# A change to a kernel

A Trainium2 kernel in raw Bass. Each change is traced through the code before it is run; then its result is given, and at the end why.

## The kernel

This version passes the check below. Parts that the changes do not touch are left out, as marked.

~~~python
import concourse.bass as bass
from concourse import mybir
from contextlib import ExitStack
def binary_conv_then_gated_ssm_block(
    nc: bass.Bass,
    x_d: bass.AP,
    conv_k_d: bass.AP,
    w1_d: bass.AP,
    w2_d: bass.AP,
    lsa_d: bass.AP,
    A_d: bass.AP,
    d_w_d: bass.AP,
# ... lines 13 to 20 left out
):
# ... lines 22 to 27 left out
    P = 128
    NB, H, W, C = x_d.shape
    HW = H * W
    NJ = C // P
    GS = C // 32
    RS = 16
    NS = H // RS
    SP = RS * W
    NT = SP // P
    TG = NT // 2
    TP = TG * P
    RT = TP // W
# ... lines 40 to 46 left out
    KS, PAD = 7, 3
# ... lines 48 to 57 left out
    assert HB * 2 == TP and NT % 2 == 0 and NB % GI == 0
    x1_d = nc.dram_tensor("x1_scratch", (NB, NJ, P, HW), fp32, kind="Internal").ap()
# ... lines 60 to 65 left out
    with ctx:
        def sb(name, shape, dt=fp32):
            return ctx.enter_context(nc.sbuf_tensor(name, shape, dt))
# ... lines 69 to 73 left out
        last_unit = sb("last_unit", [P, NJ, 2, TP])
# ... lines 75 to 77 left out
        xm = [stage[:, 3 * SP + b * TP:3 * SP + (b + 1) * TP] for b in range(2)]
        xc = [sb(f"xc{b}", [P, NJ, SP]) for b in range(2)]
        xg = [xc[b // 2][:, :, :].rearrange("p j n -> p (j n)")[:, b % 2 * SP:(b % 2 + 1) * SP].rearrange(
# ... lines 81 to 88 left out
        SQ = TP // 4
        srow = [hsum[:, SP // 2 + b * 2 * SQ:SP // 2 + (b + 1) * 2 * SQ].rearrange("p (a n) -> p a n", a=2)
                for b in range(2)]
        scratch = sb("scratch", [P, 4 * TP], fp16)
        packed, low_p = ([scratch[:, (2 * k + b) * TP:(2 * k + b + 1) * TP] for b in range(2)] for k in range(2))
# ... lines 94 to 99 left out
        over_c = sb("over_c", [P, 32])
        topsum_p = sb("topsum_p", [P, NJ, NS])
        picked = sb("picked", [12, 4 * P], bf16)
        w1 = sb("w1", [P, NJ, NRED])
        w2 = sb("w2", [NRED, C])
        xsum_p = sb("xsum_p", [P, NJ, 2 * NS])
        xsum_2 = sb("xsum_2", [P, 2, NJ])
        mean64 = sb("mean64", [P, NJ])
        x1max_p = sb("x1max_p", [P, NJ, 2 * NS])
        x1sq_p = sb("x1sq_p", [P, NJ, NS])
        xsum = sb("xsum", [P, 2, NJ])
        mean0 = sb("mean0", [P, 2, NJ])
        nmean0 = sb("nmean0", [P, 2, NJ])
        st = sb("st", [P, 16, NJ])
# ... lines 114 to 121 stand in the diff
        pmax_rows = sb("pmax_rows", [2 * NS * TG, P])
        gammas = sb("gammas", [P, NJ])
        betas = sb("betas", [P, NJ])
        psum = pb("psum", [P, 8 * 512])
        bank = [psum[:, b * 1024:(b + 1) * 1024] for b in range(4)]
        turn = bank[0:2]
        tile_ps = bank[2]
        max_ps = [bank[3][:, 0:512], bank[3][:, 512:1024]]
        grp_ps = tile_ps[:, 1008:1008 + NJ]
        st_ps = tile_ps[:, 1000:1000 + 2 * NJ]
        hid_ps = tile_ps[0:NRED, 960:962]
        gate_ps = tile_ps[:, 980:980 + NJ]
        x_strips = x_d.rearrange("b h w c -> b (h w) c")
        out_strips = out_d.rearrange("b h w c -> b (h w) c")
        def strip(t, j, s):
            return t[:, j, s * SP:(s + 1) * SP]
        NU = H2 // RT
        assert NU == NS and NTILE == 4 * NU and NU >= 4
        def unit_px(u, part):
            p0 = part * H2 * W + u * TP
            return p0, p0 + TP
        def beside(i, u):
            return u == NU - 1 and (NB - 1 - i) % 2 == 1
# ... lines 145 to 149 left out
        def unit(i, j, u):
            if beside(i, u):
                return last_unit[:, j, :, :]
            return xt[:, j, :].rearrange("p (a n) -> p a n", a=2)[:, :, u * TP:(u + 1) * TP]
        def banks(t, n):
            return t.rearrange("p (b n) -> p b n", n=512)[:, :, 0:n]
        class Steps:
            def __init__(self, eng, done, base):
                self.eng, self.done, self.base, self.n = eng, done, base, 0
            def __call__(self, ins):
                ins.then_inc(self.done, 1)
# ... lines 161 to 173 left out
        bands_out = sem("bands_out")
# ... lines 175 to 193 left out
        stored = [[sem(f"stored{u}_{j}") for j in range(NJ)] for u in range(NU)]
# ... lines 195 to 207 left out
        g_in = [sem(f"g_in{b}") for b in range(4)]
        gated = sem("gated")
        maxed = sem("maxed")
        sum_out = [sem(f"sum_out{b}") for b in range(2)]
        max_turned = sem("max_turned")
        reduced = sem("reduced")
        summed = sem("summed")
        averaged = sem("averaged")
        rows_turned = sem("rows_turned")
        rows_made = sem("rows_made")
        feats_out = sem("feats_out")
        SIGN_STEPS = 2 * NJ + NJ * NU
        ST1, ST2, ST3, ST5, ST6 = 7, 6, 8, 1, 6
        ST_STEPS = ST1 + ST2 + ST3 + ST5 + ST6
# ... lines 222 to 228 stand in the diff
        def pair(k):
            return (k - 2) % NP
        rows_ps = max_ps[1][0:2 * NS * TG, 384:384 + P]
        def turned_ps(n):
            return turn[1] if n >= NTILE - 4 and n % 2 else tile_ps
        first_ring = (tile_ps, turn[0], turn[1])
        def turns(b, ring, n):
            return (n + ring - 1 - b) // ring
        with nc.Block() as block:
            @block.sync
            def _(sp):
                def load_x(i, k):
                    p = pair(k)
                    p0, p1 = unit_px(p // 2, p % 2)
                    sp.dma_start(xin[k % 3], x_strips[i, p0:p1, :].rearrange("(p t) c -> p t c", t=TG)
                                 ).then_inc(x_in[k % 3], 16)
                def load_next_x(i, k):
# ... lines 246 to 257 stand in the diff
                                 unit(i, j, u)).then_inc(stored[u][j], 16)
                def sums_out(i, s):
                    sp.wait_ge(averaged, i * NP + 2 * s + 2)
                    sp.dma_start(feat_d[0, (i + 1) % NB, s * SP:(s + 1) * SP].rearrange("(a q n) -> q a n", a=2, q=4),
                                 srow[s % 2][0:P:32, :, :]).then_inc(sum_out[s % 2], 16)
                def max_out(i):
                    sp.wait_ge(rows_made, i + 1)
                    sp.dma_start(feat_d[1, (i + 1) % NB, :].rearrange("(b p) -> b p", p=P), pmax_rows[:, :]
                                 ).then_inc(feats_out, 16)
                for dst, src in ((kraw, conv_k_d), (w1, w1_d), (w2, w2_d), (gammas, gamma_d), (betas, beta_d)):
                    sp.dma_start(dst[:], src).then_inc(params_in, 16)
                for p in range(3):
                    load_x(0, p)
                sp.dma_start(lsa[:, :], lsa_d.broadcast_to([H, KS * KS * 2])).then_inc(lsa_in, 16)
                for p in range(3, NP):
                    load_next_x(0, p)
                for src, col in ((A_d[0, :], 0), (B_w_d[:, 0], 1), (B_b_d, 2), (C_w_d[:, 0], 3), (C_b_d, 4)):
                    for i in range(GI):
                        sp.dma_start(scol[i:P:GI, col:col + 1],
                                     src.rearrange("(n o) -> n o", o=1)).then_inc(p2_params, 16)
                for src, col in ((d_w_d[0, :], 0), (d_b_d, 1)):
                    sp.dma_start(dcol[:, col:col + 1],
                                 src.rearrange("(n o) -> n o", o=1).broadcast_to([P, 1])).then_inc(p2_params, 16)
# ... lines 281 to 324 stand in the diff
                max_out(NB - 1)
                for u in range(NU):
                    for j in range(NJ):
                        sp.wait_ge(stored[u][j], 16 * NB)
                sp.wait_ge(feats_out, 16 * NB + 1)
                for b in range(2):
                    sp.wait_ge(sum_out[b], NB * 16 * turns(b, 2, NS) + 1)
            @block.gpsimd
            def _(pool):
                steps = Steps(pool, consts_made, 0)
                steps(nc.gpsimd.memset(ident[:, :], 0.0))
                steps(nc.gpsimd.affine_select(out=ident[:, :], in_=ident[:, :], compare_op=ALU.not_equal, fill=1.0,
                                              base=0, pattern=[[-1, P]], channel_multiplier=1))
                steps(nc.gpsimd.memset(groups[:, :], 1.0))
# ... lines 339 to 357 left out
            def _(act):
# ... lines 359 to 361 left out
                def evacuate(i, n):
                    u, part, j = tile(n)
                    ago = 2 if u == NU - 1 else 1
                    if i >= ago:
                        act.wait_ge(stored[u][j], (i - ago + 1) * 16)
                        act.wait_ge(squared, (i - ago) * NP + NJ * u + j + 1)
                    act.wait_ge(turned, i * NTILE + n + 1)
                    dst = unit_part(i, j, u, part).rearrange("c (p t) -> c p t", t=TG)
                    src = (turned_ps(n) if i else first_ring[n % 3])[:, 0:TP].rearrange("c (t p) -> c p t", t=TG)
                    nc.scalar.activation(dst, src, ACT.Identity, scale=PACK if part else 1.0,
                                         accum_out=xsum_p[:, j, 2 * u + part:2 * u + part + 1]).then_inc(evacuated, 1)
                def pack(i, k, first):
                    u, j = divmod(k, NJ)
                    act.wait_ge(convolved, i * (NU * NJ) + k + 1)
                    if not (first and k < 2):
                        act.wait_ge(added, i * NTILE + 2 * k - 2)
                    nc.scalar.activation(packed[k % 2].rearrange("p (b n) -> p b n", b=2),
                                         banks(turn[k % 2], HB), ACT.Identity, bias=border[:, j:j + 1],
                                         accum_out=packsum_p[:, j, u:u + 1]).then_inc(unpack_in, 1)
                def square(i, u, j, first):
                    act.wait_ge(added, i * NTILE + 4 * u + 2 * j + 2)
                    if not (first and u == 0 and j == 0):
                        act.wait_ge(squared, i * (NU * NJ) + u * NJ + j)
                    nc.scalar.activation(squares.rearrange("p (a n) -> p a n", a=2), unit(i, j, u),
                                         ACT.Square, bias=nmean0[:, i % 2, j:j + 1],
                                         accum_out=x1sq_p[:, j, u:u + 1]).then_inc(squared, 1)
                def inverse_deviation(i):
                    act.wait_ge(var_made, i + 1)
                    nc.scalar.activation(st[:, 6, :], st[:, 5, :], ACT.Ln).then_inc(ln_made, 1)
                    act.wait_ge(ln_made, i + 1)
                    nc.scalar.activation(st[:, 7, :], st[:, 6, :], ACT.Exp, scale=-0.5).then_inc(rstd_made, 1)
                def hidden(i):
                    act.wait_ge(hid_made, i + 1)
                    nc.scalar.activation(hid2[:, :], hid_ps, ACT.Relu, accum_out=hid[:, 0:1]).then_inc(hid_in, 1)
                def gate_exp(i):
# ... lines 397 to 414 stand in the diff
                    act.wait_ge(feats_out, i * 16 + 1)
                    nc.scalar.activation(pmax_rows[:, :], rows_ps, ACT.Identity).then_inc(rows_made, 1)
                def average(i, c):
                    s, b = c // 2, c // 2 % 2
                    act.wait_ge(summed, i * NP + c + 1)
                    if c % 2 == 0:
                        act.wait_ge(sum_out[b], i * (16 * turns(b, 2, NS)) + 16 * (s // 2) + 1)
                    nc.scalar.activation(srow[b][:, c % 2, :], sum_ps(c), ACT.Identity).then_inc(averaged, 1)
                for n in range(NTILE):
                    evacuate(0, n)
                def image(i):
                    first, more, channels = i == 0, i + 1 < NB, i >= 1
                    for h in range(NP):
                        u, j = divmod(h, NJ)
# ... lines 429 to 444 stand in the diff
                        if u >= 1:
# ... lines 446 to 483 stand in the diff
            def _(dve):
                dve.wait_ge(params_in, 80)
                dve.wait_ge(consts_made, 11)
                steps = Steps(dve, taps_made, 0)
                steps(nc.vector.tensor_scalar(kval[:, :, :], kraw[:, :, :], 0.0, 4.0, ALU.is_ge, ALU.mult))
                steps(nc.vector.tensor_scalar(kval[:, :, :], kval[:, :, :], -2.0, None, ALU.add))
                steps(nc.vector.tensor_reduce(border[:, :], kval[:, :, :], AX, ALU.add))
                steps(nc.vector.tensor_scalar(border[:, :], border[:, :], -HALF, None, ALU.mult))
                for j in range(NJ):
                    for t in range(9):
                        steps(nc.vector.tensor_scalar(taps[:, j, t, :], ident[:, :], kval[:, j, t:t + 1], None, ALU.mult))
                dve.wait_ge(lsa_in, 16)
                dve.wait_ge(p2_consts, 2)
                for dh in range(KS):
                    for m in range(2 * KS):
                        dw, k = divmod(m, 2)
                        n, at = dh * 2 * KS + m, (dh * KS + dw) * 2 + k
                        if dh == 0:
                            ins = nc.vector.tensor_scalar(bands0[:, dw, k, :], shifts[:, 0:H], lsa[:, at:at + 1],
                                                          None, ALU.mult)
                        else:
                            dve.wait_ge(band_steps, n - 2 * KS + 1)
                            ins = nc.vector.scalar_tensor_tensor(
                                bands0[:, dw, k, :], shifts[:, dh:dh + H], lsa[:, at:at + 1], bands0[:, dw, k, :],
                                ALU.mult, ALU.add)
                        ins.then_inc(band_steps, 1)
# ... lines 510 to 526 left out
                def make_signs(i, u, j):
                    mean = mean0[:, i % 2, j:j + 1]
                    base = i * SIGN_STEPS + (2 * NJ + NJ * u + j if u else 3 * j)
                    if u == 0:
                        row = signs[:, j, 0:1, 1:1 + W]
                        compare(row, x_rows(i, j, NU - 1, 0, RT - 1, RT), mean, ALU.mult, PACK).then_inc(sign_steps, 1)
# ... lines 533 to 544 left out
                def add_convolution(i, u, j):
                    k = 2 * u + j
                    b = k % 2
                    base = i * (2 * NU * NJ) + 2 * k
                    dve.wait_ge(unpack_in, i * (NU * NJ) + k + 1)
# ... lines 550 to 554 left out
                    for part, conv in ((1, low_p[b]), (0, packed[b])):
                        hold(dve, unpack_steps, base + 2 - part)
                        px = unit_part(i, j, u, part)
                        nc.vector.tensor_tensor_reduce(
                            out=px, in0=conv, in1=px, scale=1.0 / PACK if part else 1.0, scalar=-3.0e38,
                            op0=ALU.add, op1=ALU.max,
                            accum_out=x1max_p[:, j, 2 * u + part:2 * u + part + 1]).then_inc(added, 1)
                m1, e2, d, var, rs, t, xmean = (st[:, k, :] for k in (2, 3, 4, 5, 7, 8, 10))
                def image_sums(i):
                    steps = Steps(dve, st_steps, i * ST_STEPS)
                    dve.wait_ge(added, i * NTILE + NTILE)
                    steps(nc.vector.tensor_reduce(st[:, 9, :], x1max_p[:, :, :], AX, ALU.max))
                    steps(nc.vector.tensor_reduce(t, packsum_p[:, :, :], AX, ALU.add))
                    steps(nc.vector.scalar_tensor_tensor(t, t, 1.0 / PACK, xsum[:, i % 2, :], ALU.mult, ALU.add))
                    dve.wait_ge(unpack_steps, i * (2 * NU * NJ) + 2 * NU * NJ)
# ... lines 570 to 577 stand in the diff
                    assert steps.n == ST1
                def image_variance(i):
                    steps = Steps(dve, st_steps, i * ST_STEPS + ST1)
                    dve.wait_ge(st_made, i + 1)
                    steps(nc.vector.tensor_scalar(m1, st_ps[:, 0:NJ], 1.0 / (GS * HW), None, ALU.mult))
                    steps(nc.vector.tensor_scalar(e2, st_ps[:, NJ:2 * NJ], 1.0 / (GS * HW), None, ALU.mult))
                    steps(nc.vector.tensor_tensor(d, m1, xmean, ALU.subtract))
                    steps(nc.vector.tensor_tensor(d, d, d, ALU.mult))
                    steps(nc.vector.tensor_tensor(var, e2, d, ALU.subtract))
                    steps(nc.vector.tensor_scalar(var, var, 0.0, EPS, ALU.max, ALU.add))
                    dve.sem_inc(var_made, 1)
                    assert steps.n == ST2
                def attention_inputs(i):
                    steps = Steps(dve, st_steps, i * ST_STEPS + ST1 + ST2)
                    dve.wait_ge(rstd_made, i + 1)
                    steps(nc.vector.tensor_tensor(t, var, rs, ALU.mult))
                    steps(nc.vector.tensor_tensor(t, t, rs, ALU.mult))
                    steps(nc.vector.tensor_scalar(t, t, -0.5, 1.5, ALU.mult, ALU.add))
                    steps(nc.vector.tensor_tensor(rs, rs, t, ALU.mult))
                    steps(nc.vector.scalar_tensor_tensor(t, st[:, 0, :], 1.0 / HW, m1, ALU.mult, ALU.subtract))
                    steps(nc.vector.tensor_tensor(fc_in[:, :, 0], t, rs, ALU.mult))
                    steps(nc.vector.tensor_tensor(t, st[:, 9, :], m1, ALU.subtract))
                    steps(nc.vector.tensor_tensor(fc_in[:, :, 1], t, rs, ALU.mult))
                    dve.sem_inc(fc_in_made, 1)
                    assert steps.n == ST3
                def gate_argument(i):
                    steps = Steps(dve, st_steps, i * ST_STEPS + ST1 + ST2 + ST3)
                    dve.wait_ge(gate_made, i + 1)
                    steps(nc.vector.tensor_scalar(st[:, 11, :], gate_ps, -1.0, 80.0, ALU.mult, ALU.min))
                    dve.sem_inc(gexp_in, 1)
                    assert steps.n == ST5
                def image_gate(i):
                    steps = Steps(dve, st_steps, i * ST_STEPS + ST1 + ST2 + ST3 + ST5)
# ... lines 611 to 628 stand in the diff
                        if i >= 1:
                            dve.wait_ge(rows_turned, i)
                    for q in range(2):
                        t0, t1 = 4 * q, min(4 * q + 4, TG)
                        dve.wait_ge(max_turned, i * NRED_STEPS + 2 * c + q + 1)
                        nc.vector.tensor_reduce(pmax[:, c * TG + t0:c * TG + t1],
                                                max_ps[q][:, 0:(t1 - t0) * P].rearrange("p (t c) -> p t c", c=P),
                                                AX, ALU.max).then_inc(reduced, 1)
                sums_of_x(0)
                mean_of_x(0)
                for h in range(4):
                    make_signs(0, h // 2, h % 2)
                def image(i):
                    more, channels = i + 1 < NB, i >= 1
                    for h in range(NP):
# ... lines 644 to 663 stand in the diff
                        mean_of_x(i + 1)
                        make_signs(i + 1, 0, 0)
                    image_sums(i)
                    if more:
# ... lines 668 to 688 stand in the diff
                    reduce_blocks(NB - 1, c)
            @block.tensor
            def _(pe):
                pe.wait_ge(consts_made, 11)
                def turn_tile(i, n):
                    u, part, j = tile(n)
                    k = (2 * u + part + 2) % NP
                    b = k % 3
                    if j == 0:
                        pe.wait_ge(x_in[b], i * (16 * turns(b, 3, NP)) + 16 * (k // 3 + 1))
                    if i == 0:
                        if n >= 3:
                            pe.wait_ge(evacuated, n - 2)
                    elif n > NTILE - 4:
# ... lines 703 to 705 left out
                    ring = turned_ps(n) if i else first_ring[n % 3]
                    for t in range(TG):
                        ins = nc.tensor.transpose(ring[:, t * P:(t + 1) * P],
                                                  xin[b][:, t, j * P:(j + 1) * P], ident[:, :])
                    ins.then_inc(turned, 1)
# ... lines 711 to 713 left out
                def stat_sums(i):
                    pe.wait_ge(sums_made, i + 1)
                    nc.tensor.matmul(st_ps, groups[:, :], st[:, 0:2, :].rearrange("p a j -> p (a j)"),
                                     start=True, stop=True).then_inc(st_made, 1)
                def hidden(i):
                    pe.wait_ge(fc_in_made, i + 1)
                    for j in range(NJ):
                        ins = nc.tensor.matmul(hid_ps, w1[:, j, :], fc_in[:, j, :], start=j == 0, stop=j == NJ - 1)
                    ins.then_inc(hid_made, 1)
                def gate(i):
                    pe.wait_ge(hid_in, i + 1)
                    for j in range(NJ):
                        ins = nc.tensor.matmul(gate_ps[:, j:j + 1], w2[:, j * P:(j + 1) * P], hid[:, :],
                                               start=True, stop=True)
                    ins.then_inc(gate_made, 1)
                def channel_sums(i, c):
                    pe.wait_ge(gated, i * NP + c + 1)
# ... lines 731 to 744 stand in the diff
                            ins = nc.tensor.transpose(max_ps[q][:, (t - 4 * q) * P:(t - 4 * q + 1) * P],
                                                      xm[c % 2][:, t * P:(t + 1) * P],
                                                      ident[:, :])
                        ins.then_inc(max_turned, 1)
                for n in range(NTILE):
                    turn_tile(0, n)
                group_sums(0)
                pe.wait_ge(taps_made, 4 + 9 * NJ)
                def max_rows(i):
# ... lines 754 to 760 stand in the diff
                    first, more, channels = i == 0, i + 1 < NB, i >= 1
                    for h in range(NP):
                        u, j = divmod(h, NJ)
                        n = 2 * (h - 2)
# ... lines 765 to 777 stand in the diff
                                turn_tile(i + 1, n)
                            dh, dw = divmod(t, 3)
                            for b in range(2):
                                r = u * RT + b * (RT // 2) + dh
                                moving = signs[:, j, r:r + RT // 2, dw:dw + W]
# ... lines 783 to 805 stand in the diff
                        if more:
                            turn_tile(i + 1, NTILE - 4 + n)
                    if channels or more:
# ... lines 809 to 834 stand in the diff
        assert NQ * 4 <= 4 * SP and NQ <= SP
        m_px, z_px, e_px, u_px = (stage[:, k * NQ:(k + 1) * NQ] for k in range(4))
        l_px = hsum[:, 0:NQ]
        R = GI * NST
        KR = 2 * GI
        hs = [stage[0:R, k * TC:(k + 1) * TC] for k in range(2)]
        ND = 4
        yrow = [stage[:, 5 * TC + k * YW:5 * TC + (k + 1) * YW] for k in range(2)]
        xcf = [xc[k][:, :, :].rearrange("p j n -> p (j n)") for k in range(2)]
        NROW = 3
        rows = [stage[:, (2 + k) * TC:(3 + k) * TC] for k in range(NROW)]
        assert 5 * TC + 2 * YW + NB * W <= 4 * SP
        decay = [xcf[k // 3][0:R, k % 3 * TC:(k % 3 + 1) * TC] for k in range(ND)]
        w_dx, w_y = xcf[1][:, TC:TC + KR], xcf[1][:, TC + 16:TC + 16 + 32]
# ... lines 849 to 896 left out
        IB = max(1, 512 // W)
# ... lines 898 to 910 left out
        def load_slot(sp, arrived, i, place, s):
            sp.dma_start(slots[s], x1_d[i, :, :, s * SP:(s + 1) * SP].rearrange("j c n -> c j n")
# ... lines 913 to 940 left out
        with nc.Block() as block:
            @block.sync
            def _(sp):
# ... lines 944 to 967 left out
                def load_y(k):
                    done = (k + 1) * NCG
                    for b in range(2):
                        sp.wait_ge(y_out[b], 16 * turns(b, 2, done))
# ... lines 972 to 1018 left out
                def step(it, more):
                    for n in range(NN):
                        if n < NS or more:
# ... lines 1022 to 1032 left out
            def _(act):
                act.wait_ge(sel_turned, 1)
                nc.scalar.activation(sel_dx, sel_ps[0:KR, 0:R], ACT.Identity).then_inc(sel_made, 1)
# ... lines 1036 to 1042 left out
                for b in range(NSB):
                    k = min(IB, NB - b * IB)
                    ins = nc.scalar.activation(s_out[:, b * IB * W:(b * IB + k) * W],
                                               s_bank[b // 2][0:H, (b % 2) * 512:(b % 2) * 512 + k * W],
                                               ACT.Sigmoid)
                ins.then_inc(s_sig, 1)
                def make_decay(n):
                    w = chunks[n][3]
                    act.wait_ge(spread_in[n % ND], 16 * (n // ND + 1))
                    nc.scalar.activation(decay[n % ND][:, 0:w], decay[n % ND][:, 0:w], ACT.Exp,
                                         scale=scol[0:R, 0:1]).then_inc(decay_made, 1)
                def evac_y(n):
# ... lines 1055 to 1057 left out
                    nc.scalar.activation(yrow[n % 2], y_ps[n % 2], ACT.Identity).then_inc(y_evac, 1)
# ... lines 1059 to 1084 left out
                nc.scalar.activation(bn[:, 5, :], bn[:, 4, :], ACT.Exp, scale=-0.5).then_inc(bn_exp, 1)
            @block.vector
            def _(dve):
# ... lines 1088 to 1095 left out
                for ins in (
# ... lines 1097 to 1100 left out
                    ins.then_inc(weights_made, 1)
# ... lines 1102 to 1155 left out
                def sums3(it):
                    for n in range(NN):
                        h, s = divmod(n, NS)
# ... lines 1159 to 1195 left out
                mean, e2, t, var, rs = (bn[:, k, :] for k in (0, 1, 2, 3, 5))
# ... lines 1197 to 1202 left out
                steps(nc.vector.tensor_tensor(t, var, rs, ALU.mult))
                steps(nc.vector.tensor_tensor(t, t, rs, ALU.mult))
                steps(nc.vector.tensor_scalar(t, t, -0.5, 1.5, ALU.mult, ALU.add))
                steps(nc.vector.tensor_tensor(rs, rs, t, ALU.mult))
                scale, shift = bn[:, 6, :], bn[:, 7, :]
                steps(nc.vector.tensor_tensor(scale, rs, gammas[:, :], ALU.mult))
                steps(nc.vector.tensor_tensor(t, mean, scale, ALU.mult))
                steps(nc.vector.tensor_tensor(shift, betas[:, :], t, ALU.subtract))
                for j in range(NJ):
                    steps(nc.vector.tensor_scalar(par[:, :, NJ + j], par[:, :, NJ + j], scale[:, j:j + 1],
# ... lines 1213 to 1277 left out
        with nc.Block() as block:
            @block.sync
            def _(sp):
                for s in range(NS):
                    sp.sem_inc(arrived4[s], 32)
                def step(it, more):
                    for n in range(NN):
                        h, s = divmod(n, NS)
# ... lines 1286 to 1288 left out
                        if n < NS or more:
# ... lines 1290 to 1298 left out
            def _(pe):
# ... lines 1300 to 1306 left out
                def step(it, more):
                    for n in range(NN):
                        if n + 2 < NN or more:
# ... lines 1310 to 1326 left out
            def _(act):
# ... lines 1328 to 1330 left out
                def relu(it, n):
                    h = n // NS % 2
                    for j in range(NJ):
                        act.wait_ge(u_made4, it * (2 * NN) + 2 * n + j + 1)
                        u = xc[n % 2][:, j, :]
                        nc.scalar.activation(u, u, ACT.Relu, bias=bn[:, 7, j:j + 1],
                                             scale=curs[:, h, NJ + j:NJ + j + 1]).then_inc(relu_made, 1)
                relu(0, 0)
                def step(it, more):
                    for n in range(NN):
                        if n + 1 < NN or more:
                            relu(it, n + 1)
                        act.wait_ge(written[n % 2], it * (16 * NS) + 16 * (n // 2) + W4)
                        for k in range(TG):
                            act.wait_ge(turned4, it * (NN * TG) + n * TG + k + 1)
                            nc.scalar.activation(outs[n % 2][:, 2 * k:2 * k + 2, :].rearrange("p t c -> p (t c)"),
                                                 out_ps[k % 4], ACT.Identity).then_inc(staged, 1)
# ... lines 1348 to 1353 left out
            def _(dve):
# ... lines 1355 to 1369 left out
                def step(it, more):
                    for n in range(NN):
                        if n + 1 < NN or more:
# ... lines 1373 to 1414 left out
~~~

## The check

Each version is built for the chip and then run in the instruction-level simulator with its race detector on. The run must end, and the outputs must be finite and agree with the reference within bounds. A version can fail by a data race, a semaphore race, a deadlock, NaN or inf, wrong values, a read of memory that it has not written, or a refusal by the build. The simulator fills memory that was never written with NaN and refuses most reads of bytes that still belong to an earlier tile.

## Change 1, to the kernel above

~~~diff
--- before.py
+++ after.py
@@ -114,8 +114,9 @@
         fc_in = sb("fc_in", [P, NJ, 2])
         hid2 = sb("hid2", [NRED, 2])
         hid = sb("hid", [NRED, 1])
-        cur = sb("cur", [P, 2, NJ])
-        gbias = sb("gbias", [P, NJ])
+        cur2 = sb("cur", [P, 2, 2, NJ])
+        cur = [cur2[:, b, :, :] for b in range(2)]
+        gbias = sb("gbias", [P, 2, NJ])
         par = sb("par", [P, NB, 2 * NJ])
         bnsum = sb("bnsum", [P, NB, 2 * NJ])
         pmax = sb("pmax", [P, 2 * NS * TG])
@@ -222,7 +223,14 @@
         NP = 2 * NU
         NRED_STEPS = 2 * NP
         def sum_ps(c):
-            return (tile_ps if c >= 11 else turn[0 if c >= 9 else c % 2])[:, 0:SQ]
+            return turn[c % 2][:, 0:SQ]
+        def strip_at(i, h, lag):
+            s = (i - 1) * NP + h - lag
+            return divmod(s, NP) if s >= 0 else None
+        def ring(i, c):
+            return (i * NP + c) % 4
+        def ring_turns(i, c):
+            return (i * NP + c) // 4 + 1
         def tile(n):
             u, part, j = (n // 4 - 1) % NU, n // 2 % 2, n % 2
             return u, part, j
@@ -246,12 +254,15 @@
                     sp.wait_ge(turned, i * NTILE + 2 * (k - 3) + 2)
                     load_x(i, k)
                 def load_g(i, c):
-                    sp.dma_start(xg[c % 4], x1_d[i, :, :, c * TP:(c + 1) * TP].rearrange("j c n -> c j n")
-                                 ).then_inc(g_in[c % 4], 16)
-                def load_next_g(i, c):
-                    sp.wait_ge(maxed, i * NP + c - 3)
-                    sp.wait_ge(summed, i * NP + c - 3)
-                    load_g(i, c)
+                    for j in range(NJ):
+                        sp.wait_ge(stored[c % NU][j], (i + 1) * 16)
+                    if i == 0 and c == 0:
+                        sp.wait_ge(bands_out, 16)
+                    if i * NP + c >= 4:
+                        sp.wait_ge(maxed, i * NP + c - 3)
+                        sp.wait_ge(summed, i * NP + c - 3)
+                    sp.dma_start(xg[ring(i, c)], x1_d[i, :, :, c * TP:(c + 1) * TP].rearrange("j c n -> c j n")
+                                 ).then_inc(g_in[ring(i, c)], 16)
                 def store(i, u, j):
                     sp.wait_ge(added, i * NTILE + 4 * u + 2 * j + 2)
                     sp.dma_start(x1_d[i, j, :, :].rearrange("c (a n) -> c a n", a=2)[:, :, u * TP:(u + 1) * TP],
@@ -281,44 +292,28 @@
                 sp.wait_ge(band_steps, KS * 2 * KS)
                 sp.dma_start(bands_d, bands0.rearrange("p d k h -> p (d k h)")).then_inc(bands_out, 16)
                 def image(i):
-                    more, channels = i + 1 < NB, i >= 1
+                    more = i + 1 < NB
                     if more:
                         sp.wait_ge(turned, i * NTILE + NTILE)
                         for p in range(3):
                             load_x(i + 1, p)
-                    if i >= 2:
-                        sums_out(i - 2, NS - 2)
-                        sums_out(i - 2, NS - 1)
-                    if channels:
-                        for u in range(NU):
-                            for j in range(NJ):
-                                sp.wait_ge(stored[u][j], i * 16)
-                        if i == 1:
-                            sp.wait_ge(bands_out, 16)
-                        if i >= 2:
-                            sp.wait_ge(maxed, (i - 1) * NP)
-                            sp.wait_ge(summed, (i - 1) * NP)
-                        for c in range(4):
-                            load_g(i - 1, c)
                     for h in range(NP):
                         if h >= 3 and more:
                             load_next_x(i + 1, h)
                         if h >= 1:
                             store(i, (h - 1) // 2, (h - 1) % 2)
-                        if h >= 5 and channels:
-                            load_next_g(i - 1, h - 1)
-                        if h == 4 and i >= 2:
+                        if at := strip_at(i, h, 1):
+                            load_g(*at)
+                        if h % 2 == 0 and (at := strip_at(i, h, 6)):
+                            sums_out(at[0], at[1] // 2)
+                        if h == 7 and i >= 2:
                             max_out(i - 2)
-                        if h >= 6 and h % 2 == 0 and channels:
-                            sums_out(i - 1, (h - 6) // 2)
                     store(i, NU - 1, NJ - 1)
-                    if channels:
-                        load_next_g(i - 1, NP - 1)
-                        sums_out(i - 1, 4)
                 for i in range(NB):
                     image(i)
-                sums_out(NB - 2, NS - 2)
-                sums_out(NB - 2, NS - 1)
+                load_g(NB - 2, NP - 1)
+                for s in range(4, NS):
+                    sums_out(NB - 2, s)
                 max_out(NB - 2)
                 for s in range(NS):
                     sums_out(NB - 1, s)
@@ -397,18 +392,18 @@
                     act.wait_ge(gexp_in, i + 1)
                     nc.scalar.activation(st[:, 12, :], st[:, 11, :], ACT.Exp).then_inc(gexp_made, 1)
                 def apply_gate(i, c, resident=False):
-                    b = c % 4
+                    b = ring(i, c)
                     if c == 0:
                         act.wait_ge(gate_in, i + 1)
-                    if resident and c >= 4:
+                    if resident:
                         act.wait_ge(maxed, i * NP + c - 3)
                         act.wait_ge(summed, i * NP + c - 3)
-                    if not resident:
-                        act.wait_ge(g_in[b], i * (16 * turns(b, 4, NP)) + 16 * (c // 4 + 1))
+                    else:
+                        act.wait_ge(g_in[b], 16 * ring_turns(i, c))
                     for j in range(NJ):
                         src = xt[:, j, c * TP:(c + 1) * TP] if resident else xg[b][:, j, :]
-                        ins = nc.scalar.activation(xg[b][:, j, :], src, ACT.Identity, bias=gbias[:, j:j + 1],
-                                                   scale=cur[:, 1, j:j + 1])
+                        ins = nc.scalar.activation(xg[b][:, j, :], src, ACT.Identity, bias=gbias[:, i % 2, j:j + 1],
+                                                   scale=cur[i % 2][:, 1, j:j + 1])
                     ins.then_inc(gated, 1)
                 def max_rows(i):
                     act.wait_ge(rows_turned, i + 1)
@@ -429,16 +424,11 @@
                         if h >= 2 and more:
                             evacuate(i + 1, 2 * (h - 2))
                         pack(i, h, first)
-                        if h >= 5 and channels:
-                            average(i - 1, h - 5)
+                        if at := strip_at(i, h, 5):
+                            average(*at)
                         if h >= 2 and more:
                             evacuate(i + 1, 2 * (h - 2) + 1)
-                        if h == 0 and i >= 2:
-                            average(i - 2, 11)
-                            average(i - 2, 12)
-                        if h == 1 and i >= 2:
-                            average(i - 2, 13)
-                        if h == 3 and i >= 2:
+                        if h == 5 and i >= 2:
                             max_rows(i - 2)
                         if h == 0 and channels:
                             hidden(i - 1)
@@ -446,38 +436,37 @@
                             square(i, u - 1, j, first)
                         if h == 1 and channels:
                             gate_exp(i - 1)
-                        if h >= 3 and channels:
-                            apply_gate(i - 1, h - 3)
+                        if at := strip_at(i, h, 3):
+                            apply_gate(*at)
                     def evacuate_next(n):
                         if more:
                             evacuate(i + 1, NTILE - 4 + n)
                     evacuate_next(0)
                     evacuate_next(1)
-                    if channels:
-                        average(i - 1, 9)
                     evacuate_next(2)
                     evacuate_next(3)
-                    if channels:
-                        average(i - 1, 10)
                     square(i, NU - 1, 0, first)
                     square(i, NU - 1, 1, first)
-                    if channels:
-                        apply_gate(i - 1, 11)
-                        apply_gate(i - 1, 12)
-                        apply_gate(i - 1, 13)
                     inverse_deviation(i)
                 for i in range(NB):
                     image(i)
+                hidden(NB - 1)
+                apply_gate(NB - 2, 11)
+                average(NB - 2, 9)
+                gate_exp(NB - 1)
+                apply_gate(NB - 2, 12)
+                average(NB - 2, 10)
+                apply_gate(NB - 2, 13)
                 average(NB - 2, 11)
+                apply_gate(NB - 1, 0, True)
                 average(NB - 2, 12)
+                apply_gate(NB - 1, 1, True)
                 average(NB - 2, 13)
                 max_rows(NB - 2)
-                hidden(NB - 1)
-                gate_exp(NB - 1)
-                for c in range(NP):
+                for c in range(2, NP):
                     apply_gate(NB - 1, c, True)
-                    if c >= 1:
-                        average(NB - 1, c - 1)
+                    average(NB - 1, c - 2)
+                average(NB - 1, NP - 2)
                 average(NB - 1, NP - 1)
                 max_rows(NB - 1)
             @block.vector
@@ -570,8 +559,6 @@
                     steps(nc.vector.tensor_reduce(st[:, 15, :], topsum_p[:, :, :], AX, ALU.add))
                     steps(nc.vector.scalar_tensor_tensor(st[:, 0, :], st[:, 15, :], 1.0 - 1.0 / PACK, t, ALU.mult, ALU.add))
                     steps(nc.vector.tensor_copy(xmean, mean0[:, i % 2, :]))
-                    if i >= 1:
-                        reduce_blocks(i - 1, 10)
                     dve.wait_ge(squared, i * (NS * NJ) + NS * NJ)
                     steps(nc.vector.tensor_reduce(st[:, 1, :], x1sq_p[:, :, :], AX, ALU.add))
                     dve.sem_inc(sums_made, 1)
@@ -611,18 +598,20 @@
                     dve.wait_ge(gexp_made, i + 1)
                     steps(nc.vector.tensor_scalar(st[:, 13, :], st[:, 12, :], 1.0, None, ALU.add))
                     steps(nc.vector.reciprocal(st[:, 14, :], st[:, 13, :]))
-                    steps(nc.vector.tensor_tensor(cur[:, 1, :], rs, st[:, 14, :], ALU.mult))
-                    steps(nc.vector.tensor_scalar(cur[:, 0, :], m1, -1.0, None, ALU.mult))
+                    now = cur[i % 2]
+                    steps(nc.vector.tensor_tensor(now[:, 1, :], rs, st[:, 14, :], ALU.mult))
+                    steps(nc.vector.tensor_scalar(now[:, 0, :], m1, -1.0, None, ALU.mult))
                     steps(nc.vector.tensor_copy(par[:, bass.ds((i + 1) % NB, 1), :],
-                                                cur[:, :, :].rearrange("p (o a) j -> p o (a j)", o=1)))
-                    steps(nc.vector.tensor_tensor(gbias[:, :], cur[:, 0, :], cur[:, 1, :], ALU.mult))
+                                                now.rearrange("p (o a) j -> p o (a j)", o=1)))
+                    steps(nc.vector.tensor_tensor(gbias[:, i % 2, :], now[:, 0, :], now[:, 1, :], ALU.mult))
                     dve.sem_inc(gate_in, 1)
                     assert steps.n == ST6
                 def max_halves(i, c):
                     dve.wait_ge(gated, i * NP + c + 1)
                     if c >= 2:
                         dve.wait_ge(max_turned, i * NRED_STEPS + 2 * (c - 1))
-                    nc.vector.tensor_tensor(xm[c % 2], xg[c % 4][:, 0, :], xg[c % 4][:, 1, :], ALU.max
+                    b = ring(i, c)
+                    nc.vector.tensor_tensor(xm[c % 2], xg[b][:, 0, :], xg[b][:, 1, :], ALU.max
                                             ).then_inc(maxed, 1)
                 def reduce_blocks(i, c):
                     if c == 0:
@@ -644,20 +633,15 @@
                         u, j = divmod(h, NJ)
                         if u + 2 < NU:
                             make_signs(i, u + 2, j)
-                        if h >= 4 and channels:
-                            max_halves(i - 1, h - 4)
-                        if h >= 5 and channels:
-                            reduce_blocks(i - 1, h - 5)
-                        if h == 1 and i >= 2:
-                            reduce_blocks(i - 2, 13)
+                        if at := strip_at(i, h, 4):
+                            max_halves(*at)
+                        if at := strip_at(i, h, 5):
+                            reduce_blocks(*at)
                         add_convolution(i, u, j)
                         if h == 0 and channels:
                             gate_argument(i - 1)
                         if h == 1 and channels:
                             image_gate(i - 1)
-                    if channels:
-                        max_halves(i - 1, 10)
-                        reduce_blocks(i - 1, 9)
                     if more:
                         sums_of_x(i + 1)
                     if more:
@@ -668,21 +652,19 @@
                         for h in range(1, 4):
                             make_signs(i + 1, h // 2, h % 2)
                     image_variance(i)
-                    if channels:
-                        max_halves(i - 1, 11)
-                        max_halves(i - 1, 12)
                     attention_inputs(i)
-                    if channels:
-                        reduce_blocks(i - 1, 11)
-                        reduce_blocks(i - 1, 12)
-                        max_halves(i - 1, 13)
                 dve.sem_inc(feats_out, 1)
                 for i in range(NB):
                     image(i)
-                reduce_blocks(NB - 2, 13)
+                max_halves(NB - 2, 10)
+                reduce_blocks(NB - 2, 9)
                 gate_argument(NB - 1)
                 image_gate(NB - 1)
+                for c in range(11, NP):
+                    max_halves(NB - 2, c)
+                    reduce_blocks(NB - 2, c - 1)
                 max_halves(NB - 1, 0)
+                reduce_blocks(NB - 2, NP - 1)
                 for c in range(NP):
                     if c + 1 < NP:
                         max_halves(NB - 1, c + 1)
@@ -731,14 +713,14 @@
                     for j in range(NJ):
                         for q in range(4):
                             ins = nc.tensor.matmul(sum_ps(c)[32 * q:32 * (q + 1), :], over_c[:, :],
-                                                   xg[c % 4][:, j, q * SQ:(q + 1) * SQ],
+                                                   xg[ring(i, c)][:, j, q * SQ:(q + 1) * SQ],
                                                    start=j == 0, stop=j == NJ - 1)
                     ins.then_inc(summed, 1)
                 def blocks_back(i, c):
                     pe.wait_ge(maxed, i * NP + c + 1)
-                    if c == 0 and i >= 1:
-                        pe.wait_ge(rows_made, i)
                     for q in range(2):
+                        if c == 0 and i >= 1 and q == 1:
+                            pe.wait_ge(rows_made, i)
                         if c >= 1:
                             pe.wait_ge(reduced, i * NRED_STEPS + 2 * c + q - 1)
                         for t in range(4 * q, min(4 * q + 4, TG)):
@@ -754,7 +736,7 @@
                     pe.wait_ge(reduced, i * NRED_STEPS + NRED_STEPS)
                     nc.tensor.transpose(rows_ps, pmax[:, :], ident[:, :]).then_inc(rows_turned, 1)
                 def channels_late(i, c):
-                    pe.wait_ge(averaged, i * NP + c)
+                    pe.wait_ge(averaged, i * NP + c - 1)
                     channel_sums(i, c)
                     blocks_back(i, c)
                 def image(i):
@@ -765,13 +747,9 @@
                         pe.wait_ge(signs_made, i * NP + 2 * min(u + 1, NU - 1) + j + 1)
                         if not (first and h < 2):
                             pe.wait_ge(unpack_in, i * NP + h - 1)
-                        if h == 0 and i >= 2:
-                            pe.wait_ge(averaged, (i - 2) * NP + 11)
-                        if h == 2 and i >= 2:
-                            pe.wait_ge(averaged, (i - 2) * NP + NP)
                         if h == 2 and channels:
                             pe.wait_ge(gexp_in, i)
-                        if h >= 6 and channels:
+                        if strip_at(i, h, 6):
                             pe.wait_ge(averaged, (i - 1) * NP + h - 5)
                         for t in range(9):
                             if t == 5 and h >= 2 and more:
@@ -783,23 +761,16 @@
                                 ins = nc.tensor.matmul(turn[h % 2][:, b * 512:b * 512 + HB], taps[:, j, t, :],
                                                        moving, start=t == 0, stop=t == 8)
                         ins.then_inc(convolved, 1)
-                        if h == 0:
-                            if i >= 2:
-                                channels_late(i - 2, 11)
-                                channels_late(i - 2, 12)
-                            if channels:
-                                hidden(i - 1)
-                        if h == 1:
-                            if channels:
-                                gate(i - 1)
-                            if i >= 2:
-                                channels_late(i - 2, NP - 1)
-                        if h == 3 and i >= 2:
+                        if h == 0 and channels:
+                            hidden(i - 1)
+                        if h == 1 and channels:
+                            gate(i - 1)
+                        if h == 5 and i >= 2:
                             max_rows(i - 2)
-                        if h >= 5 and channels:
+                        if at := strip_at(i, h, 5):
                             pe.wait_ge(unpack_in, i * NP + h)
-                            channel_sums(i - 1, h - 5)
-                            blocks_back(i - 1, h - 5)
+                            channel_sums(*at)
+                            blocks_back(*at)
                         if h >= 2 and more:
                             turn_tile(i + 1, n + 1)
                     def turn_next(n):
@@ -809,26 +780,21 @@
                         turn_next(0)
                         pe.wait_ge(unpack_in, i * NP + NP)
                         turn_next(1)
-                    if channels:
-                        channels_late(i - 1, 9)
                     turn_next(2)
                     turn_next(3)
-                    if channels:
-                        channels_late(i - 1, 10)
                     if more:
                         group_sums(i + 1)
                     stat_sums(i)
                 for i in range(NB):
                     image(i)
-                for c in range(11, NP):
+                hidden(NB - 1)
+                channels_late(NB - 2, 9)
+                gate(NB - 1)
+                for c in range(10, NP):
                     channels_late(NB - 2, c)
                 max_rows(NB - 2)
-                hidden(NB - 1)
-                gate(NB - 1)
                 for c in range(NP):
-                    pe.wait_ge(averaged, (NB - 1) * NP + (c if c >= 9 else c - 1))
-                    channel_sums(NB - 1, c)
-                    blocks_back(NB - 1, c)
+                    channels_late(NB - 1, c)
                 max_rows(NB - 1)
         KP = P // NB
         NQ = HW // KP
~~~

### Trace

Step 1. Hunks in order.
- `cur` becomes two views of one tile `[P,2,2,NJ]`; `gbias` becomes `[P,2,NJ]`.
- `sum_ps(c)` is now always `turn[c % 2][:, 0:SQ]`. `strip_at`, `ring` and `ring_turns` are new.
- Sync: `load_g` takes in the waits on `stored`, `bands_out`, `maxed` and `summed`. Loads trail by lag 1, `sums_out` by lag 6, and `max_out` moves to h 7. There is a new tail.
- ACT: `apply_gate` uses `ring`, `g_in` turns and `cur[i % 2]`, at lag 3. `average` goes to lag 5. `max_rows(i - 2)` moves from h 3 to h 5. New tail.
- DVE: `image_gate` writes `cur[i % 2]`. `max_halves` is at lag 4 and `reduce_blocks` at lag 5. New tail.
- PE: `blocks_back` waits on `rows_made` only before q 1. `channels_late` waits for one `averaged` less. `max_rows(i - 2)` moves from h 3 to h 5. Sums are at lag 5. New tail.

Step 2. Sizes. Strip indices end at 13, so NP = 14, NU = NS = 7, NTILE = 28. W is not printed, and these checks use only the counts. NB is not printed either. The passing code has branches under `i >= 2`, and `beside` alternates images. `KP = P // NB` and `NQ = HW // KP` suggest an NB that divides 128. With images i >= 2 present, that gives NB of at least 4.

Step 3. `strip_at`. At i=0 it gives None for all h. At i=1, h=5, lag 5, s=0 gives `(0, 0)`, a non-empty tuple and so true. At i=2, h=0, lag 5, s=9 gives `(0, 9)`. At the last image with h=13, the lags 1, 3, 4 and 5 reach strips 12, 10, 9 and 8. The tails begin at load 13, gate 11, max 10, and average/reduce/sums 9, so no strip is skipped or doubled.

Step 4. Is the four-slot ring safe across images? Strip g = 14i + c uses slot g % 4. The load waits for `maxed` and `summed` at g - 3, so strip g - 4 is consumed. ACT waits `g_in[b]` at 16(g//4 + 1): g=14 is slot 2 with value 64, its fourth load (2, 6, 10, 14). Load g+4 waits on `maxed` for g, which follows `gated` for g, so two loads never share the semaphore in flight. The resident path carries the same two waits, which close it.

Step 5. Can `cur` be overwritten early? `image_gate(i - 1)` runs at h=1 of image i and writes `cur[(i - 1) % 2]`, last read by `apply_gate(i - 3, 13)`. DVE ran `max_halves(i - 3, 13)` at h=3 of image i - 1 and waited on `gated`. That wait orders the write. The views are `[P,2,NJ]`, and the rearrangement into `par` keeps its shape.

Step 6. PSUM `turn`. At h, the convolution fills `turn[h % 2]`. The sum at lag 5 has the other parity, and `pe.wait_ge(unpack_in, i * NP + h)` shows convolution h - 1 was read. At h + 1 the convolution waits for `averaged` (i-1)*14 + h - 4, so the sum was copied out. At i=2, h=0 strip 9 of image 0 goes to `turn[1]`, where tile 27 stood. The convolution's wait on `signs_made` stands behind it; the chain from evacuation through the means includes left-out lines. In the last image the wait `unpack_in, i * NP + NP` stands before `channels_late(NB - 2, 9)`. Later strips wait for average c - 2, which is the same buffer.

Step 7. `xm` across images: `max_halves(i - 1, 0)` has no `max_turned` wait. DVE already did `reduce_blocks(i - 2, 12)` at h=3, which waits for the transposes reading `xm[0]`. Strip 13 is reduced at h=4, before `max_halves(i - 1, 1)` at h=5. In the tail, reduce 12 precedes `max_halves(NB - 1, 0)`. Both slots are covered.

Step 8. Moving `max_rows` to h=5. PE needs `reduced` for all of image i - 2, finished by DVE at h=4. DVE's `reduce_blocks(i - 1, 0)` at h=5 waits `rows_turned` i - 1, given by PE's `max_rows(i - 2)`, which stands before the sums. That pair does not lock.

Step 9. Does the `rows_made` wait reach its increment? Take i=2, h=5, with image 3 to come (`more`). PE in order:
- convolution 5, with `turn_tile(3, 6)` issued inside at t=5;
- `max_rows(0)`, rows_turned = 1;
- `channel_sums(1, 0)`;
- `blocks_back(1, 0)`: q=0 transposes, then for q=1 `pe.wait_ge(rows_made, i)` with i=1;
- only then `turn_tile(3, 7)`, since n = 2*(5-2) = 6 and n + 1 = 7.

ACT at the same h:
- `evacuate(3, 6)`, `pack(2, 5)`, `average(1, 0)`;
- `evacuate(3, 7)`, which executes `act.wait_ge(turned, i * NTILE + n + 1)`, that is 3*28 + 8 = 92;
- only then `max_rows(0)`, whose `.then_inc(rows_made, 1)` gives the first increment.

`turned` reaches 92 only by `turn_tile(3, 7)`, which PE has behind its wait for `rows_made` >= 1. `rows_made` reaches 1 only by ACT's `max_rows(0)`, which ACT has behind `turned` >= 92.

Step 10. Can anything break that cycle? The only printed increment of `rows_made` is in ACT's `max_rows`, and this is its first call. The Trainium skill ("PSUM — Partial Sum Buffer") states that ScalarE's queue is strict FIFO and that matmuls start and complete in program order. The waits stand in each engine's own instruction stream, so neither engine passes its wait. Moving the wait from before q=0 to before q=1 frees only the q=0 transposes; tile 7 still stands after q=1. Before the change ACT's `max_rows` was at h=3 and `blocks_back(i - 1, 0)` at h=5, two iterations apart; that distance is now zero.

Step 11. Does an earlier fault exist? At i=1, `blocks_back(0, 0)` has i=0 and skips the wait, and `max_rows` needs i >= 2, so images 0 and 1 pass this point. Steps 4 to 7 show no race before i=2, h=5. At the last image `more` is false, no tile 7 exists, and the cycle is absent, so it needs NB >= 4 (step 2).

Step 12. The cycle at i=2, h=5 is certain on every schedule. ACT waits for tile 7 of image 3, and PE waits for the max rows of image 0. No race found comes earlier. The forecast is a hang, with NB at least 4 as the one inferred fact.

Verdict before the run: it deadlocks (chance of passing: 3 in 100).

### Result

The version deadlocked.

~~~text
DeadlockException: Deadlock detected!
simulate(): machine quiescent with 30 timeline(s) still parked — deadlock:
  core 0 I-14702: parked on SemWait { wait: SyncWait { sync_type: semaphore, id: 165, ant_name: Some("rows_made"), wait_mode: sem_ge_imm, wait_value: Some(1), wait_reg: None }, receive_overhead_ns: 29 }
  core 0 I-26104: parked on SemWait { wait: SyncWait { sync_type: semaphore, id: 96, ant_name: Some("barrier_Pool_Activation_PE_DVE_SP_gather"), wait_mode: sem_ge_imm, wait_value: Some(4), wait_reg: None }, receive_overhead_ns: 8 }
  core 0 I-2917: parked on SemWait { wait: SyncWait { sync_type: semaphore, id: 112, ant_name: Some("turned"), wait_mode: sem_ge_imm, wait_value: Some(92), wait_reg: None }, receive_overhead_ns: 8 }
[cut]
~~~

## Trying a fix

Step 9 found this: one wait is PE's for `rows_made` at 1, the other ACT's for `turned` at 92. The repair must place ACT's `max_rows(i - 2)` before its second `evacuate`; PE's `rows_made` wait still guards the bank of `rows_ps`.

~~~diff
--- before.py
+++ after.py
@@ -427,8 +427,8 @@
                         if at := strip_at(i, h, 5):
                             average(*at)
+                        if h == 5 and i >= 2:
+                            max_rows(i - 2)
                         if h >= 2 and more:
                             evacuate(i + 1, 2 * (h - 2) + 1)
-                        if h == 5 and i >= 2:
-                            max_rows(i - 2)
                         if h == 0 and channels:
                             hidden(i - 1)
~~~

PE issues `max_rows(0)` and `channel_sums(1, 0)` before its `rows_made` wait, so ACT's `average` and moved `max_rows` can finish; then tile 7 follows. The earlier `feats_out` wait needs only `max_out` of the previous image, at h 7. No count or space changes. The tails recount without a cycle. The remaining risk is a race the hang hid, mainly around tile 27 in `turn[1]`, whose ordering likely rests on left-out lines. Chance of passing: 83 in 100.

The patched version passed the check.

The patched version passed, so the simulator found no second fault, in later images and tails included; it was not run on a chip. The patch cures the fault. It keeps every move of the change, with ACT's `max_rows` still at h = 5, and gives up only copying tile 7 out of PSUM ahead of the max rows there. The forecast's remark on tile 27 in `turn[1]` rested on left-out lines, as it said. The forecast's "must" is too strong: on the printed lines, issuing PE's `turn_tile(i + 1, n + 1)` ahead of `blocks_back` would also open this cycle, though that was not run.

## Why change 1 failed

The deciding rule comes from the code: each engine meets its waits in its own program order, so a raise that stands behind a wait cannot help to meet that wait. A chip would hang too, since the Trainium skill's page on debugging hangs lists unsatisfiable semaphore waits as a cause; not run there. Before the change ACT's `max_rows` stood at h = 3, two iterations ahead of PE's wait.

The trace in hindsight. The forecast of a hang was right. Step 9 decided it by setting PE's and ACT's order in one iteration side by side. Step 2's "NB of at least 4" was inferred from `P // NB`; the hang bears it out, since the tile that ACT waited for belongs to image 3. Step 6 rested partly on left-out lines for `turn[1]` at h = 0. The hang came before h = 5 of image 2 was complete and so did not settle the later trips or the tails; the patched version's pass finds no race there, in the simulator.

To carry over. When a call that raises a semaphore is moved into the same loop iteration as the wait on it, write out both engines' instruction order for that iteration and check that nothing placed before the raise waits for something placed after the wait.
